# A change to a kernel

A Trainium2 kernel in Tile for eight cores. Each change is traced through the code before it is run; then its result is given, and at the end why.

## The inputs

From the reference program:

~~~python
kernel_name = 'mk_adaln_ffn_d1_seqx_r4_062ded'
~~~

The reference program's inputs, by name, type and shape, before any split over the cores:

~~~text
x: bfloat16 [64, 64, 256]
cond_8: bfloat16 [64, 8]
L0_cond_W_base: bfloat16 [256, 256]
L0_cond_b_base: bfloat16 [256]
L0_cond_As: bfloat16 [8, 16, 256]
L0_cond_Bs: bfloat16 [8, 256, 16]
L0_ffn_gate_w: bfloat16 [8, 256]
L0_ffn_w_gate: bfloat16 [8, 256, 352]
L0_ffn_w_up: bfloat16 [8, 256, 352]
L0_ffn_w_down: bfloat16 [8, 352, 256]
L0_ffn_sw_gate: bfloat16 [256, 704]
L0_ffn_sw_up: bfloat16 [256, 704]
L0_ffn_sw_down: bfloat16 [704, 256]
~~~

## The kernel

This version passes the check below.

~~~python
import concourse.bass as bass
import concourse.tile as tile
from concourse import mybir
from concourse.libnrt import (
    PhysicalAddress,
    get_dma_mask_from_physical,
    logical_to_physical_core_id,
)
BF = mybir.dt.bfloat16
F32 = mybir.dt.float32
ACT = mybir.ActivationFunctionType
OP = mybir.AluOpType
AX = mybir.AxisListType
ET = mybir.EngineType
C = 56
LIMIT = C
GDT = F32
EULER = 2.718281828459045
NC8 = [list(range(8))]
def input_shard_spec():
    ax = ("core_a", "core_b", "hbm")
    return {"x": (ax, None, None), "cond_8": (ax, None)}
def kernel(tc, ins, outs):
    nc = tc.nc
    out = outs[0].rearrange("b s d -> (b s) d")
    x = ins["x"].rearrange("b s d -> (b s) d")
    with (
        tc.sbuf_pool(name="const", bufs=1) as cp,
        tc.sbuf_pool(name="work", bufs=3) as wp,
        tc.psum_pool(name="ps", bufs=1) as pp,
        tc.manual_schedule(engines={ET.PE, ET.Activation, ET.DVE, ET.Pool}),
    ):
        ident = cp.tile([128, 128], BF, name="ident")
        nc.gpsimd.memset(ident[:], 1.0)
        nc.gpsimd.affine_select(out=ident[:], in_=ident[:], compare_op=OP.is_equal, fill=0.0, base=0, pattern=[[1, 128]], channel_multiplier=-1)
        xs = cp.tile([128, 4, 256], BF, name="xs")
        nc.sync.dma_start(out=xs[:, 0:2], in_=x[0:256].rearrange("(t p) d -> p t d", p=128))
        nc.scalar.dma_start(out=xs[:, 2:4], in_=x[256:512].rearrange("(t p) d -> p t d", p=128))
        wb = cp.tile([128, 2, 256], BF, name="wb")
        nc.scalar.dma_start(out=wb[:], in_=ins["L0_cond_W_base"].rearrange("(k p) c -> p k c", p=128))
        As = cp.tile([128, 256], BF, name="As")
        nc.sync.dma_start(out=As[:], in_=ins["L0_cond_As"].rearrange("e r c -> (e r) c"))
        Bs = cp.tile([128, 2, 8, 16], BF, name="Bs")
        for k in range(2):
            nc.sync.dma_start(out=Bs[:, k], in_=ins["L0_cond_Bs"][:, k * 128:(k + 1) * 128, :].rearrange("e o r -> o e r"))
        cw = cp.tile([8, 8], BF, name="cw")
        nc.gpsimd.dma_start(out=cw[:], in_=ins["cond_8"][:, :])
        gw = cp.tile([8, 256], BF, name="gw")
        nc.gpsimd.dma_start(out=gw[:], in_=ins["L0_ffn_gate_w"][:, :])
        bb = cp.tile([128, 2], BF, name="bb")
        nc.gpsimd.dma_start(out=bb[:], in_=ins["L0_cond_b_base"].rearrange("(k p) -> p k", p=128))
        swg = cp.tile([128, 2, 704], BF, name="swg")
        nc.sync.dma_start(out=swg[:], in_=ins["L0_ffn_sw_gate"].rearrange("(k p) f -> p k f", p=128))
        swu = cp.tile([128, 2, 704], BF, name="swu")
        nc.sync.dma_start(out=swu[:], in_=ins["L0_ffn_sw_up"].rearrange("(k p) f -> p k f", p=128))
        wg = cp.tile([128, 8, 2, 384], BF, name="wg")
        wu = cp.tile([128, 8, 2, 384], BF, name="wu")
        wd = cp.tile([128, 8, 3, 256], BF, name="wd")
        swd = cp.tile([128, 6, 256], BF, name="swd")
        for e in range(8):
            nc.sync.dma_start(out=wg[:, e, :, 0:352], in_=ins["L0_ffn_w_gate"][e].rearrange("(k p) f -> p k f", p=128))
            nc.sync.dma_start(out=wu[:, e, :, 0:352], in_=ins["L0_ffn_w_up"][e].rearrange("(k p) f -> p k f", p=128))
            nc.sync.dma_start(out=wd[:, e, 0:2], in_=ins["L0_ffn_w_down"][e, 0:256].rearrange("(k p) d -> p k d", p=128))
            nc.sync.dma_start(out=wd[0:96, e, 2], in_=ins["L0_ffn_w_down"][e, 256:352])
        nc.sync.dma_start(out=swd[:, 0:5], in_=ins["L0_ffn_sw_down"][0:640, :].rearrange("(k p) d -> p k d", p=128))
        nc.sync.dma_start(out=swd[64:128, 5], in_=ins["L0_ffn_sw_down"][640:704, :])
        warm = cp.tile([128, 512], BF, name="warm")
        nc.vector.memset(warm[:], 0.0)
        lut = cp.tile([128, 1], F32, name="lut")
        nc.scalar.activation(lut[:], warm[:, 0:1], ACT.Silu)
        two8 = cp.tile([8, 8], BF, name="two8")
        nc.gpsimd.tensor_scalar(out=two8[:], in0=ident[0:8, 0:8], scalar1=2.0, scalar2=None, op0=OP.mult)
        one = cp.tile([128, 1], BF, name="one")
        nc.gpsimd.memset(one[:], 1.0)
        io8 = cp.tile([128, 8], F32, name="io8")
        nc.gpsimd.iota(io8[:], pattern=[[1, 8]], base=0, channel_multiplier=0, allow_small_or_imprecise_dtypes=True)
        ut = cp.tile([128, 128], BF, name="ut")
        nc.gpsimd.memset(ut[:], 1.0)
        nc.gpsimd.affine_select(out=ut[:], in_=ut[:], compare_op=OP.is_gt, fill=0.0, base=0, pattern=[[1, 128]], channel_multiplier=-1)
        iof = cp.tile([128, C], F32, name="iof")
        nc.gpsimd.iota(iof[:], pattern=[[1, C]], base=1, channel_multiplier=0, allow_small_or_imprecise_dtypes=True)
        ioc = cp.tile([128, C], BF, name="ioc")
        nc.gpsimd.tensor_copy(ioc[:], iof[:])
        cwx = cp.tile([8, 8, 16], BF, name="cwx")
        nc.gpsimd.tensor_copy(cwx[:], cw[:].unsqueeze(2).to_broadcast([8, 8, 16]))
        sid = cp.tile([128, 1], F32, name="sid")
        nc.gpsimd.iota(sid[:], pattern=[[0, 1]], base=1, channel_multiplier=1, allow_small_or_imprecise_dtypes=True)
        nc.gpsimd.tensor_scalar(out=sid[64:128], in0=sid[64:128], scalar1=-64.0, scalar2=None, op0=OP.add)
        ee = cp.tile([128, 32], F32, name="ee")
        nc.gpsimd.memset(ee[:], EULER)
        bbf = cp.tile([128, 2], F32, name="bbf")
        nc.gpsimd.tensor_copy(bbf[:], bb[:])
        ggb = [cp.tile([128, 3, 2, 64], BF, name=f"ggb{i}") for i in range(4)]
        for i in range(4):
            nc.vector.memset(ggb[i][:], 0.0)
        gs = [cp.tile([128, 512], BF, name=f"gs{j}") for j in range(6)]
        nc.vector.memset(gs[5][0:64], 0.0)
        nc.vector.memset(swd[0:64, 5], 0.0)
        for w in (wg, wu):
            nc.gpsimd.memset(w[:, :, :, 352:384], 0.0)
        swt = cp.tile([128, 2, 2, 64], BF, name="swt")
        nc.gpsimd.tensor_copy(swt[:, :, 0], swg[:, :, 640:704])
        nc.gpsimd.tensor_copy(swt[:, :, 1], swu[:, :, 640:704])
        res = cp.tile([128, 4, 256], F32, name="res")
        pK = pp.tile([128, 512], F32, name="pK", tag="po", bufs=2)
        for _ in range(5):
            nc.tensor.matmul(pK[:], warm[:, 0:128], warm[:], start=True, stop=True)
        xT = cp.tile([128, 2, 512], BF, name="xT")
        def x_transpose(c):
            pX = pp.tile([128, 512], BF, name="pX", tag="pg", bufs=2)
            for t in range(4):
                nc.tensor.transpose(pX[:, t * 128:(t + 1) * 128], xs[:, t, c * 128:(c + 1) * 128], ident[:])
            nc.vector.tensor_copy(xT[:, c], pX[:])
        WT = [cp.tile([128, 2, 128], BF, name=f"WT{m}") for m in range(2)]
        def w_transpose(m):
            pW = pp.tile([128, 2, 128], BF, name="pW", tag="pW")
            for c in range(2):
                nc.tensor.transpose(pW[:, c], wb[:, m, c * 128:(c + 1) * 128], ident[:])
            nc.scalar.copy(WT[m][:], pW[:])
        x_transpose(0)
        pA = pp.tile([128, 2, 128], BF, name="pA", tag="pA")
        for c in range(2):
            nc.tensor.transpose(pA[:, c], As[:, c * 128:(c + 1) * 128], ident[:])
        AT = cp.tile([128, 2, 128], BF, name="AT")
        nc.scalar.copy(AT[:], pA[:])
        x_transpose(1)
        w_transpose(0)
        pS = pp.tile([128, 8], F32, name="pS", tag="pu", bufs=2)
        wx = cp.tile([128, 8], F32, name="wx")
        nc.tensor.matmul(pS[:], cwx[:].rearrange("p e r -> p (e r)"), two8[:], start=True, stop=True)
        nc.vector.tensor_copy(wx[:], pS[:])
        pH = pp.tile([128, 512], F32, name="pH", tag="pg", bufs=2)
        for c in range(2):
            nc.tensor.matmul(pH[:], AT[:, c], xT[:, c], start=(c == 0), stop=(c == 1))
        w_transpose(1)
        pB = pp.tile([128, 2, 128], BF, name="pB", tag="pu", bufs=2)
        for c in range(2):
            nc.tensor.transpose(pB[:, c], Bs[:, c].rearrange("p e r -> p (e r)"), ident[:])
        BT = cp.tile([128, 2, 128], BF, name="BT")
        nc.scalar.copy(BT[:], pB[:])
        hr = [slice(0, 256), slice(256, 512)]
        hs = [cp.tile([128, 256], BF, name=f"hs{h}") for h in range(2)]
        for h in range(2):
            nc.vector.tensor_tensor(
                out=hs[h][:].rearrange("p (b s) -> p b s", b=4),
                in0=pH[:, hr[h]].rearrange("p (b s) -> p b s", b=4),
                in1=wx[:, 4 * h:4 * h + 4].unsqueeze(2).to_broadcast([128, 4, 64]),
                op=OP.mult,
            )
        xp = cp.tile([128, 2, 512], BF, name="xp")
        pY = [[pp.tile([128, 256], F32, name=f"pY{m}{h}", tag=("po", "pu")[m], bufs=2) for h in range(2)] for m in range(2)]
        pG = pp.tile([128, 2, 8], BF, name="pG", tag="pA")
        for c in range(2):
            nc.tensor.transpose(pG[:, c], gw[:, c * 128:(c + 1) * 128], ident[0:8, 0:8])
        gT = cp.tile([128, 2, 8], BF, name="gT")
        for h in range(2):
            for m in range(2):
                for c in range(2):
                    nc.tensor.matmul(pY[m][h][:], WT[m][:, c], xT[:, c, hr[h]], start=(c == 0), stop=False)
            for m in range(2):
                nc.tensor.matmul(pY[m][h][:], BT[:, m], hs[h][:], start=False, stop=True)
                if m:
                    nc.vector.tensor_scalar(out=xp[:, m, hr[h]], in0=pY[m][h][:], scalar1=bbf[:, m:m + 1], scalar2=None, op0=OP.add)
                else:
                    nc.scalar.activation(xp[:, m, hr[h]], pY[m][h][:], ACT.Identity, bias=bbf[:, m:m + 1])
            if h == 0:
                nc.scalar.copy(gT[:], pG[:])
        lg = cp.tile([128, 4, 8], F32, name="lg")
        mx = cp.tile([128, 4, 8], F32, name="mx")
        mask = cp.tile([128, 32], BF, name="mask")
        qc = cp.tile([128, 2, 4, 8], BF, name="qc")
        q, comb = qc[:, 0], qc[:, 1]
        ex = cp.tile([128, 4, 8], F32, name="ex")
        em = cp.tile([128, 4, 8], F32, name="em")
        pL = pp.tile([128, 4, 8], F32, name="pL", tag="pA")
        def logits(ts):
            for t in ts:
                for c in range(2):
                    nc.tensor.matmul(pL[:, t], xp[:, c, t * 128:(t + 1) * 128], gT[:, c], start=(c == 0), stop=(c == 1))
        def top2():
            nc.vector.tensor_copy(lg[:], pL[:])
            ix = cp.tile([128, 4, 8], mybir.dt.uint32, name="ix")
            for t in range(4):
                nc.vector.max(mx[:, t], lg[:, t])
            for t in range(4):
                nc.vector.max_index(ix[:, t], mx[:, t], lg[:, t])
            ixf = cp.tile([128, 4, 2], F32, name="ixf")
            nc.vector.tensor_copy(ixf[:], ix[:, :, 0:2])
            mk2 = cp.tile([128, 2, 4, 8], F32, name="mk2")
            for j in range(2):
                nc.vector.tensor_tensor(
                    out=mk2[:, j], in0=io8[:].unsqueeze(1).to_broadcast([128, 4, 8]),
                    in1=ixf[:, :, j:j + 1].to_broadcast([128, 4, 8]), op=OP.is_equal)
            nc.vector.tensor_tensor(out=mask[:], in0=mk2[:, 0].rearrange("p t e -> p (t e)"), in1=mk2[:, 1].rearrange("p t e -> p (t e)"), op=OP.add)
        def slots():
            pP = pp.tile([128, 32], F32, name="pP", tag="pA")
            nc.tensor.matmul(pP[:], ut[:], mask[:], start=True, stop=True)
            nc.vector.scalar_tensor_tensor(out=q.rearrange("p t e -> p (t e)"), in0=pP[:], scalar=1.0, in1=mask[:], op0=OP.add, op1=OP.mult)
        def weights_exp():
            ls = cp.tile([128, 4, 8], F32, name="ls")
            nc.gpsimd.tensor_tensor(out=ls[:], in0=lg[:], in1=mx[:, :, 0:1].to_broadcast([128, 4, 8]), op=OP.subtract)
            nc.gpsimd.tensor_tensor(out=ex[:].rearrange("p t e -> p (t e)"), in0=ee[:], in1=ls[:].rearrange("p t e -> p (t e)"), op=OP.pow)
            nc.gpsimd.tensor_tensor(out=em[:].rearrange("p t e -> p (t e)"), in0=ex[:].rearrange("p t e -> p (t e)"), in1=mask[:], op=OP.mult)
            nc.gpsimd.tensor_copy(res[:], xs[:])
        def weights():
            Z = cp.tile([128, 4], F32, name="Z")
            nc.vector.tensor_reduce(out=Z[:], in_=ex[:], axis=AX.X, op=OP.add)
            den = cp.tile([128, 4], F32, name="den")
            nc.vector.tensor_reduce(out=den[:], in_=em[:], axis=AX.X, op=OP.add)
            nc.vector.scalar_tensor_tensor(out=den[:], in0=Z[:], scalar=1e-20, in1=den[:], op0=OP.mult, op1=OP.add)
            nc.vector.reciprocal(den[:], den[:])
            nc.vector.scalar_tensor_tensor(out=comb, in0=em[:], scalar=2.5, in1=den[:].unsqueeze(2).to_broadcast([128, 4, 8]), op0=OP.mult, op1=OP.mult)
        xk = cp.tile([128, 4, 256], BF, name="xk")
        def tokmajor():
            pT = pp.tile([128, 4, 256], BF, name="pT", tag="pW")
            for t in range(4):
                for c in range(2):
                    nc.tensor.transpose(pT[:, t, c * 128:(c + 1) * 128], xp[:, c, t * 128:(t + 1) * 128], ident[:])
            nc.scalar.copy(xk[:], pT[:])
        def shared_glu(j):
            if j == 5:
                pg = pp.tile([128, 512], F32, name="pg", tag="pg", bufs=2)
                for c in range(2):
                    nc.tensor.matmul(pg[:], swt[:, c].rearrange("p a f -> p (a f)"), xp[:, c], start=(c == 0), stop=(c == 1))
                sg = wp.tile([128, 512], BF, name="sg", tag="sg")
                nc.scalar.activation(sg[64:128], pg[0:64], ACT.Silu)
                nc.vector.tensor_tensor(out=gs[5][64:128], in0=pg[64:128], in1=sg[64:128], op=OP.mult)
                return
            w = slice(j * 128, (j + 1) * 128)
            pg = pp.tile([128, 512], F32, name="pg", tag="pg", bufs=2)
            pu = pp.tile([128, 512], F32, name="pu", tag="pu", bufs=2)
            rs = [slice(0, 512)] if j else [slice(0, 256), slice(256, 512)]
            for i, r in enumerate(rs):
                for c in range(2):
                    nc.tensor.matmul(pg[:, r], swg[:, c, w], xp[:, c, r], start=(c == 0), stop=(c == 1))
                for c in range(2):
                    nc.tensor.matmul(pu[:, r], swu[:, c, w], xp[:, c, r], start=(c == 0), stop=(c == 1))
                if j == 0 and i == 0:
                    logits(range(4))
            if j == 0:
                top2()
            sg = wp.tile([128, 512], BF, name="sg", tag="sg")
            nc.scalar.activation(sg[:], pg[:], ACT.Silu)
            nc.vector.tensor_tensor(out=gs[j][:], in0=pu[:], in1=sg[:], op=OP.mult)
        S = [cp.tile([128, 8, C], BF, name=f"S{t}") for t in range(4)]
        xg = [cp.tile([128, 2, 8, 2, C], BF, name=f"xg{g}") for g in range(2)]
        def select(t):
            nc.vector.tensor_tensor(out=S[t][:], in0=ioc[:].unsqueeze(1).to_broadcast([128, 8, C]),
                                    in1=q[:, t].unsqueeze(2).to_broadcast([128, 8, C]), op=OP.is_equal)
        def gather(t):
            for c in range(2):
                pX2 = pp.tile([128, 8, C], GDT, name="pX2", tag="pA" if c else "pW")
                nc.tensor.matmul(pX2[:].rearrange("p e c -> p (e c)"), xk[:, t, c * 128:(c + 1) * 128], S[t][:].rearrange("p e c -> p (e c)"), start=True, stop=True)
                dst = xg[t // 2][:, c, :, t % 2, :]
                if c and t != 1:
                    nc.vector.tensor_copy(dst, pX2[:])
                else:
                    nc.scalar.copy(dst, pX2[:])
        Y = [cp.tile([128, 8, 256], BF, name=f"Y{g}") for g in range(2)]
        ST = [cp.tile([128, 8, 128], BF, name=f"ST{g}") for g in range(2)]
        live = {}
        def glu(g, e):
            pg = pp.tile([128, 3, 2 * C], F32, name="pg", tag="pg", bufs=2)
            pu = pp.tile([128, 3, 2 * C], F32, name="pu", tag="pu", bufs=2)
            for w, p in ((wg, pg), (wu, pu)):
                for j in range(3):
                    for c in range(2):
                        nc.tensor.matmul(p[:, j], w[:, e, c, j * 128:(j + 1) * 128], xg[g][:, c, e].rearrange("p t c -> p (t c)"), start=(c == 0), stop=(c == 1))
            sg = wp.tile([128, 3, 2 * C], BF, name="sgr", tag="sgr")
            nc.scalar.activation(sg[:], pg[:], ACT.Silu)
            gg = ggb[e % 4]
            nc.vector.tensor_tensor(out=gg[:, :, :, 0:C], in0=pu[:].rearrange("p j (t c) -> p j t c", t=2), in1=sg[:].rearrange("p j (t c) -> p j t c", t=2), op=OP.mult)
            live[g, e] = gg
        def down(g, e):
            gg = live.pop((g, e))
            po = pp.tile([128, 256], F32, name="poy", tag="po", bufs=2)
            for j in range(3):
                m = 128 if j < 2 else 96
                nc.tensor.matmul(po[:], gg[:m, j].rearrange("p t c -> p (t c)"), wd[:m, e, j], start=(j == 0), stop=(j == 2))
            nc.scalar.copy(Y[g][:, e], po[:])
        qcT = cp.tile([64, 128], BF, name="qcT")
        qd = tc.dram_tile([64, 128], BF, name="qd")
        qb = [cp.tile([128, 2, 1024], BF, name=f"qb{g}") for g in range(2)]
        def spread():
            pQ = pp.tile([64, 128], BF, name="pQ", tag="pA")
            nc.tensor.transpose(pQ[:], qc[:].rearrange("p a t e -> p (a t e)"), ident[:])
            nc.scalar.copy(qcT[:], pQ[:])
            nc.sync.dma_start(out=qd[:, :], in_=qcT[:])
            for t in range(4):
                r = slice((t % 2) * 64, (t % 2) * 64 + 64)
                src = qd[:, :].rearrange("(a t e) k -> t a (e k)", a=2, t=4)[t]
                nc.sync.dma_start(out=qb[t // 2][r], in_=src.unsqueeze(0).to_broadcast([64, 2, 1024]))
        def scatter(g, h):
            r = slice(h * 512, (h + 1) * 512)
            nc.vector.scalar_tensor_tensor(out=ST[g][:].rearrange("p e k -> p (e k)")[:, r], in0=qb[g][:, 0, r], scalar=sid[:, 0:1], in1=qb[g][:, 1, r], op0=OP.is_equal, op1=OP.mult)
        over = cp.tile([1, 1], mybir.dt.int32, name="over")
        def count():
            pN = pp.tile([1, 32], F32, name="pN", tag="po", bufs=2)
            nc.tensor.matmul(pN[:], one[:], mask[:], start=True, stop=True)
            nc.vector.tensor_reduce(out=over[:], in_=pN[:], axis=AX.X, op=OP.max)
        def overflow():
            co = cp.tile([128, 4, 8], F32, name="co")
            nc.vector.scalar_tensor_tensor(out=co[:], in0=q, scalar=float(C), in1=comb, op0=OP.is_gt, op1=OP.mult)
            go = cp.tile([128, 3, 512], BF, name="go")
            with tc.For_i(0, 8) as e:
                with tc.For_i(0, 3) as j:
                    pg = pp.tile([128, 512], F32, name="pgo", tag="pg", bufs=2)
                    pu = pp.tile([128, 512], F32, name="puo", tag="pu", bufs=2)
                    for w, p in ((wg, pg), (wu, pu)):
                        for c in range(2):
                            nc.tensor.matmul(p[:], w[:, bass.ds(e, 1), c, bass.ds(j * 128, 128)], xp[:, c], start=(c == 0), stop=(c == 1))
                    sg = wp.tile([128, 512], BF, name="sgo", tag="sg")
                    nc.scalar.activation(sg[:], pg[:], ACT.Silu)
                    nc.vector.tensor_tensor(out=go[:, bass.ds(j, 1)], in0=pu[:], in1=sg[:], op=OP.mult)
                with tc.For_i(0, 4) as t:
                    po = pp.tile([128, 256], F32, name="poo", tag="po", bufs=2)
                    for j in range(3):
                        m = 128 if j < 2 else 96
                        nc.tensor.matmul(po[:], go[:m, j, bass.ds(t * 128, 128)], wd[:m, bass.ds(e, 1), j], start=(j == 0), stop=(j == 2))
                    nc.vector.scalar_tensor_tensor(out=res[:, bass.ds(t, 1)], in0=po[:], scalar=co[:, bass.ds(t, 1), bass.ds(e, 1)], in1=res[:, bass.ds(t, 1)], op0=OP.mult, op1=OP.add)
        pC = {}
        fin = [cp.tile([128, 256], BF, name=f"fin{t}") for t in range(4)]
        recv = [cp.tile([128, 8, 256], BF, name=f"recv{t}") for t in range(4)]
        def shared_mm(t, r):
            pD = pp.tile([128, 256], F32, name="pD", tag="po", bufs=2)
            for j in range(6):
                nc.tensor.matmul(pD[:, r], gs[j][:, t * 128:(t + 1) * 128], swd[:, j, r], start=(j == 0), stop=(j == 5))
            return pD
        full = slice(0, 256)
        def shared_first(t):
            pD = shared_mm(t, full)
            nc.vector.tensor_tensor(out=res[:, t], in0=pD[:], in1=res[:, t], op=OP.add)
        def shared_last(t, r):
            pD = shared_mm(t, r)
            nc.vector.tensor_tensor(out=fin[t][:, r], in0=pD[:, r], in1=res[:, t, r], op=OP.add)
        def combine(g):
            for tt in range(2):
                pC[2 * g + tt] = pp.tile([128, 256], F32, name=f"pC{tt}", tag="pA" if tt else "pW")
            for e in range(8):
                for tt in range(2):
                    r = slice(tt * 64, (tt + 1) * 64)
                    nc.tensor.matmul(pC[2 * g + tt][:], ST[g][r, e], Y[g][r, e], start=(e == 0), stop=(e == 7))
        def routed_add(t, dst):
            nc.vector.tensor_tensor(out=dst, in0=pC[t][:], in1=res[:, t], op=OP.add)
        n_eng = 8
        pieces = [(0, slice(0, 128)), (1, slice(0, 128)), (2, slice(0, 64)), (2, slice(64, 128)), (3, slice(0, 128))]
        def exchange(cc, ids):
            for arm in tc.SwitchCoreId([ET.Pool], n=512):
                rank = arm.logical % 8
                root = logical_to_physical_core_id((arm.logical - rank) % 128, arm.node_id_4 & 1, trn_type="TRN2")
                pa = PhysicalAddress.from_phys(root)
                reach = get_dma_mask_from_physical(arm.pa.phys, root)
                eng = [i for i in range(16) if reach >> i & 1][:n_eng]
                for i in ids:
                    t, r = pieces[i]
                    cc.remote_dma(recv[t][r, rank], fin[t][r], remote_sem=cc.sems[i], local_sem=cc.sems[5],
                                  pid=pa.pnc, routing_id=pa.rid, dma_engine_mask=sum(1 << i for i in eng))
                    if rank == 0:
                        cc.wait_inc(cc.sems[i], 8 * n_eng, acquire=[recv[t][r]])
                if ids[-1] == 4:
                    cc.wait_inc(cc.sems[5], 5 * n_eng, acquire_for_writing=[f[:] for f in fin], block_collective=True)
            for arm in tc.SwitchCoreId([ET.SP], n=512):
                if arm.logical % 8 == 0:
                    for i in ids:
                        t, r = pieces[i]
                        nc.sync.dma_start(out=out.rearrange("(r t p) d -> t p r d", r=8, p=128)[t][r], in_=recv[t][r])
        with tc.collective(replica_groups=NC8, shared_outs=[r[:] for r in recv], sems=6) as cc:
            shared_glu(0)
            weights_exp()
            shared_glu(1)
            tokmajor()
            slots()
            select(0)
            shared_glu(2)
            select(1)
            shared_glu(3)
            count()
            gather(0)
            shared_glu(4)
            gather(1)
            shared_glu(5)
            glu(0, 0)
            glu(0, 1)
            weights()
            down(0, 0)
            glu(0, 2)
            down(0, 1)
            spread()
            select(2)
            glu(0, 3)
            down(0, 2)
            select(3)
            gather(2)
            glu(0, 4)
            down(0, 3)
            gather(3)
            shared_first(0)
            shared_first(1)
            worst = nc.values_load(over[0:1, 0:1], min_val=0, max_val=128)
            with tc.If(worst > LIMIT):
                overflow()
            glu(0, 5)
            down(0, 4)
            glu(0, 6)
            down(0, 5)
            glu(0, 7)
            down(0, 6)
            scatter(0, 0)
            glu(1, 0)
            down(0, 7)
            scatter(0, 1)
            glu(1, 1)
            down(1, 0)
            glu(1, 2)
            down(1, 1)
            combine(0)
            routed_add(0, fin[0][:])
            routed_add(1, fin[1][:])
            exchange(cc, [0, 1])
            for e in range(3, 8):
                glu(1, e)
                down(1, e - 1)
                if e in (4, 5):
                    scatter(1, e - 4)
            shared_first(2)
            down(1, 7)
            combine(1)
            routed_add(2, fin[2][:])
            routed_add(3, res[:, 3])
            shared_last(3, full)
            exchange(cc, [2, 3, 4])
~~~

## The check

Each version is built for the chip and then run in the instruction-level simulator with its race detector on. The run must end, and the outputs must be finite and agree with the reference within bounds. A version can fail by a data race, a semaphore race, a deadlock, NaN or inf, wrong values, a read of memory that it has not written, or a refusal by the build. The simulator fills memory that was never written with NaN and refuses most reads of bytes that still belong to an earlier tile. Tile gives a tile its slot at its first write; tiles of one tag take their slots in the order in which the code first writes them, while other ready work may be reordered; a deadlock over slots is found when the kernel is built.

## Change 1, to the kernel above

~~~diff
--- before.py
+++ after.py
@@ -13,8 +13,8 @@
 AX = mybir.AxisListType
 ET = mybir.EngineType
 C = 56
-LIMIT = C
-GDT = F32
+CP = 100
+CO = CP - C
 EULER = 2.718281828459045
 NC8 = [list(range(8))]
 def input_shard_spec():
@@ -79,18 +79,21 @@
         nc.gpsimd.affine_select(out=ut[:], in_=ut[:], compare_op=OP.is_gt, fill=0.0, base=0, pattern=[[1, 128]], channel_multiplier=-1)
         iof = cp.tile([128, C], F32, name="iof")
         nc.gpsimd.iota(iof[:], pattern=[[1, C]], base=1, channel_multiplier=0, allow_small_or_imprecise_dtypes=True)
-        ioc = cp.tile([128, C], BF, name="ioc")
-        nc.gpsimd.tensor_copy(ioc[:], iof[:])
+        ioc = [cp.tile([128, C], BF, name=f"ioc{i}") for i in range(2)]
+        nc.gpsimd.tensor_copy(ioc[0][:], iof[:])
+        nc.gpsimd.tensor_scalar(out=ioc[1][:], in0=iof[:], scalar1=-1.0, scalar2=C + 1.0, op0=OP.mult, op1=OP.add)
         cwx = cp.tile([8, 8, 16], BF, name="cwx")
         nc.gpsimd.tensor_copy(cwx[:], cw[:].unsqueeze(2).to_broadcast([8, 8, 16]))
         sid = cp.tile([128, 1], F32, name="sid")
         nc.gpsimd.iota(sid[:], pattern=[[0, 1]], base=1, channel_multiplier=1, allow_small_or_imprecise_dtypes=True)
-        nc.gpsimd.tensor_scalar(out=sid[64:128], in0=sid[64:128], scalar1=-64.0, scalar2=None, op0=OP.add)
+        nc.gpsimd.tensor_scalar(out=sid[64:128], in0=sid[64:128], scalar1=-1.0, scalar2=C + 65.0, op0=OP.mult, op1=OP.add)
+        gate = cp.tile([128, 1], F32, name="gate")
+        nc.gpsimd.memset(gate[:], 1.0)
         ee = cp.tile([128, 32], F32, name="ee")
         nc.gpsimd.memset(ee[:], EULER)
         bbf = cp.tile([128, 2], F32, name="bbf")
         nc.gpsimd.tensor_copy(bbf[:], bb[:])
-        ggb = [cp.tile([128, 3, 2, 64], BF, name=f"ggb{i}") for i in range(4)]
+        ggb = [cp.tile([128, 3, CO + 64], BF, name=f"ggb{i}") for i in range(4)]
         for i in range(4):
             nc.vector.memset(ggb[i][:], 0.0)
         gs = [cp.tile([128, 512], BF, name=f"gs{j}") for j in range(6)]
@@ -102,6 +105,8 @@
         nc.gpsimd.tensor_copy(swt[:, :, 0], swg[:, :, 640:704])
         nc.gpsimd.tensor_copy(swt[:, :, 1], swu[:, :, 640:704])
         res = cp.tile([128, 4, 256], F32, name="res")
+        xg = [cp.tile([128, 2, 8, CP], BF, name=f"xg{g}") for g in range(2)]
+        nc.gpsimd.memset(xg[0][:, :, :, C:CP], 0.0)
         pK = pp.tile([128, 512], F32, name="pK", tag="po", bufs=2)
         for _ in range(5):
             nc.tensor.matmul(pK[:], warm[:, 0:128], warm[:], start=True, stop=True)
@@ -201,6 +206,7 @@
             nc.gpsimd.tensor_tensor(out=ls[:], in0=lg[:], in1=mx[:, :, 0:1].to_broadcast([128, 4, 8]), op=OP.subtract)
             nc.gpsimd.tensor_tensor(out=ex[:].rearrange("p t e -> p (t e)"), in0=ee[:], in1=ls[:].rearrange("p t e -> p (t e)"), op=OP.pow)
             nc.gpsimd.tensor_tensor(out=em[:].rearrange("p t e -> p (t e)"), in0=ex[:].rearrange("p t e -> p (t e)"), in1=mask[:], op=OP.mult)
+            nc.gpsimd.memset(xg[1][:, :, :, C:CP], 0.0)
             nc.gpsimd.tensor_copy(res[:], xs[:])
         def weights():
             Z = cp.tile([128, 4], F32, name="Z")
@@ -243,40 +249,41 @@
             nc.scalar.activation(sg[:], pg[:], ACT.Silu)
             nc.vector.tensor_tensor(out=gs[j][:], in0=pu[:], in1=sg[:], op=OP.mult)
         S = [cp.tile([128, 8, C], BF, name=f"S{t}") for t in range(4)]
-        xg = [cp.tile([128, 2, 8, 2, C], BF, name=f"xg{g}") for g in range(2)]
         def select(t):
-            nc.vector.tensor_tensor(out=S[t][:], in0=ioc[:].unsqueeze(1).to_broadcast([128, 8, C]),
+            nc.vector.tensor_tensor(out=S[t][:], in0=ioc[t % 2][:].unsqueeze(1).to_broadcast([128, 8, C]),
                                     in1=q[:, t].unsqueeze(2).to_broadcast([128, 8, C]), op=OP.is_equal)
         def gather(t):
             for c in range(2):
-                pX2 = pp.tile([128, 8, C], GDT, name="pX2", tag="pA" if c else "pW")
+                pX2 = pp.tile([128, 8, C], F32, name="pX2", tag="pA" if c else "pW")
                 nc.tensor.matmul(pX2[:].rearrange("p e c -> p (e c)"), xk[:, t, c * 128:(c + 1) * 128], S[t][:].rearrange("p e c -> p (e c)"), start=True, stop=True)
-                dst = xg[t // 2][:, c, :, t % 2, :]
-                if c and t != 1:
-                    nc.vector.tensor_copy(dst, pX2[:])
+                if t % 2:
+                    dst = xg[t // 2][:, c, :, CO:CP]
+                    nc.vector.tensor_tensor(out=dst, in0=pX2[:], in1=dst, op=OP.add)
                 else:
-                    nc.scalar.copy(dst, pX2[:])
+                    nc.scalar.copy(xg[t // 2][:, c, :, 0:C], pX2[:])
         Y = [cp.tile([128, 8, 256], BF, name=f"Y{g}") for g in range(2)]
         ST = [cp.tile([128, 8, 128], BF, name=f"ST{g}") for g in range(2)]
         live = {}
         def glu(g, e):
-            pg = pp.tile([128, 3, 2 * C], F32, name="pg", tag="pg", bufs=2)
-            pu = pp.tile([128, 3, 2 * C], F32, name="pu", tag="pu", bufs=2)
+            pg = pp.tile([128, 3, CP], F32, name="pg", tag="pg", bufs=2)
+            pu = pp.tile([128, 3, CP], F32, name="pu", tag="pu", bufs=2)
             for w, p in ((wg, pg), (wu, pu)):
                 for j in range(3):
                     for c in range(2):
-                        nc.tensor.matmul(p[:, j], w[:, e, c, j * 128:(j + 1) * 128], xg[g][:, c, e].rearrange("p t c -> p (t c)"), start=(c == 0), stop=(c == 1))
-            sg = wp.tile([128, 3, 2 * C], BF, name="sgr", tag="sgr")
+                        nc.tensor.matmul(p[:, j], w[:, e, c, j * 128:(j + 1) * 128], xg[g][:, c, e], start=(c == 0), stop=(c == 1))
+            sg = wp.tile([128, 3, CP], BF, name="sgr", tag="sgr")
             nc.scalar.activation(sg[:], pg[:], ACT.Silu)
             gg = ggb[e % 4]
-            nc.vector.tensor_tensor(out=gg[:, :, :, 0:C], in0=pu[:].rearrange("p j (t c) -> p j t c", t=2), in1=sg[:].rearrange("p j (t c) -> p j t c", t=2), op=OP.mult)
+            nc.vector.tensor_tensor(out=gg[:, :, 0:CP], in0=pu[:], in1=sg[:], op=OP.mult)
             live[g, e] = gg
         def down(g, e):
             gg = live.pop((g, e))
             po = pp.tile([128, 256], F32, name="poy", tag="po", bufs=2)
             for j in range(3):
                 m = 128 if j < 2 else 96
-                nc.tensor.matmul(po[:], gg[:m, j].rearrange("p t c -> p (t c)"), wd[:m, e, j], start=(j == 0), stop=(j == 2))
+                a = gg[:m, j, 0:64]
+                two = bass.AP(a.tensor, a.offset, [a.ap[0], (CO, 2), (1, 64)])
+                nc.tensor.matmul(po[:], two, wd[:m, e, j], start=(j == 0), stop=(j == 2))
             nc.scalar.copy(Y[g][:, e], po[:])
         qcT = cp.tile([64, 128], BF, name="qcT")
         qd = tc.dram_tile([64, 128], BF, name="qd")
@@ -295,12 +302,18 @@
             nc.vector.scalar_tensor_tensor(out=ST[g][:].rearrange("p e k -> p (e k)")[:, r], in0=qb[g][:, 0, r], scalar=sid[:, 0:1], in1=qb[g][:, 1, r], op0=OP.is_equal, op1=OP.mult)
         over = cp.tile([1, 1], mybir.dt.int32, name="over")
         def count():
-            pN = pp.tile([1, 32], F32, name="pN", tag="po", bufs=2)
-            nc.tensor.matmul(pN[:], one[:], mask[:], start=True, stop=True)
-            nc.vector.tensor_reduce(out=over[:], in_=pN[:], axis=AX.X, op=OP.max)
+            pN = pp.tile([1, 48], F32, name="pN", tag="po", bufs=2)
+            nc.tensor.matmul(pN[:, 0:32], one[:], mask[:], start=True, stop=True)
+            for i in range(2):
+                nc.tensor.matmul(pN[:, 32:48], one[:], mask[:].rearrange("p (g i e) -> p i g e", i=2, e=8)[:, i], start=(i == 0), stop=(i == 1))
+            top = cp.tile([1, 2], F32, name="top")
+            nc.vector.tensor_reduce(out=top[:, 0:1], in_=pN[:, 0:32], axis=AX.X, op=OP.max)
+            nc.vector.tensor_reduce(out=top[:, 1:2], in_=pN[:, 32:48], axis=AX.X, op=OP.max)
+            nc.vector.scalar_tensor_tensor(out=over[:], in0=top[:, 0:1], scalar=float(CO), in1=top[:, 1:2], op0=OP.add, op1=OP.max)
         def overflow():
+            nc.vector.memset(gate[:], 0.0)
             co = cp.tile([128, 4, 8], F32, name="co")
-            nc.vector.scalar_tensor_tensor(out=co[:], in0=q, scalar=float(C), in1=comb, op0=OP.is_gt, op1=OP.mult)
+            nc.vector.tensor_copy(co[:], comb)
             go = cp.tile([128, 3, 512], BF, name="go")
             with tc.For_i(0, 8) as e:
                 with tc.For_i(0, 3) as j:
@@ -341,7 +354,7 @@
                     r = slice(tt * 64, (tt + 1) * 64)
                     nc.tensor.matmul(pC[2 * g + tt][:], ST[g][r, e], Y[g][r, e], start=(e == 0), stop=(e == 7))
         def routed_add(t, dst):
-            nc.vector.tensor_tensor(out=dst, in0=pC[t][:], in1=res[:, t], op=OP.add)
+            nc.vector.scalar_tensor_tensor(out=dst, in0=pC[t][:], scalar=gate[:, 0:1], in1=res[:, t], op0=OP.mult, op1=OP.add)
         n_eng = 8
         pieces = [(0, slice(0, 128)), (1, slice(0, 128)), (2, slice(0, 64)), (2, slice(64, 128)), (3, slice(0, 128))]
         def exchange(cc, ids):
@@ -396,8 +409,8 @@
             gather(3)
             shared_first(0)
             shared_first(1)
-            worst = nc.values_load(over[0:1, 0:1], min_val=0, max_val=128)
-            with tc.If(worst > LIMIT):
+            worst = nc.values_load(over[0:1, 0:1], min_val=0, max_val=256)
+            with tc.If(worst > CP):
                 overflow()
             glu(0, 5)
             down(0, 4)
~~~

### Trace

1. Hunks in order.
 - Constants: `LIMIT` and `GDT` leave; `CP = 100` and `CO = 44` arrive.
 - `ioc` becomes two tables; `sid[64:128]` is remapped; `gate` is set to 1.0; `ggb` becomes `[128, 3, 108]`.
 - `xg` becomes `[128, 2, 8, 100]`, is declared earlier, and Pool zeroes columns 56:100 (`xg[0]` early, `xg[1]` in `weights_exp`).
 - `select` takes `ioc[t % 2]`; `gather` adds odd tiles into 44:100.
 - `glu` works on 100 columns; `down` uses a hand-built stationary pattern.
 - `count` adds pair sums in `pN` columns 32:48; `overflow` zeroes `gate` and takes all of `comb`.
 - `routed_add` multiplies by `gate`; the test is `worst > CP`.

2. Names. `GDT` was read only in `gather`, now `F32`; `LIMIT` only in the `If`, now `CP`. `ioc[:]` was read only in `select`, now indexed. No stale name remains.

3. Column map. `iof` holds 1..56. `ioc[1]` is -iof+57, so 56, 55, ..., 1, all exact in bf16. An odd tile's matmul column i holds slot 56-i and lands at column 44+i, so slot s sits at column 100-s. An even tile's slot s sits at column s-1. Do they collide? Even occupies 0..n0-1 and odd 100-n1..99; they are disjoint exactly when n0+n1 <= 100. Each side also needs n <= 56.

4. Does the test cover both limits? `over` is max(top0 + 44, top1): top0 = 56 gives 100, not above `CP`; 57 gives 101, above. A pair sum of 101 also exceeds. The largest value is max(172, 256) = 256, which matches `max_val=256`.

5. Pair sums in `pN`. Mask column is t*8+e. Pattern `"p (g i e) -> p i g e"` with i=2, e=8 gives g=2, t = 2g+i. Slice i is [128, 2, 8], 16 columns. The first trip has start=True and the second adds, giving n(2g)+n(2g+1). Does the second group's start harm columns 0:32? The Trainium skill's PSUM page says the first flag clears bits of the whole bank, not data; group one is finished, so its values stay. Columns 32:48 have set bits when i=1 arrives, so it adds.
 The output is [1, 16] against a moving [128, 2, 8]. Element counts agree, and `overflow` in the printed kernel feeds a 3-D moving `wd[:m, bass.ds(e, 1), j]` into a 2-D `po`, so rank alone does not refuse it.

6. Could DVE reduce `pN[:, 0:32]` while PE writes 32:48 of the same bank? The matmuls precede the reduces in the code, and Tile serializes same-bank pairs of two engines within one tensor. `top` is written in both halves before `over` reads it. Each `top` and `over` operand sits on partition 0.

7. Who writes `xg` before each read? `gather(0)` on ACT writes 0:56; Pool wrote 56:100. `gather(1)` reads `dst` 44:100: columns 44..55 from ACT, 56..99 from Pool. Both writers precede it in code, so dependencies order them. The same holds for `xg[1]`: memset in `weights_exp`, then `gather(2)`, then `gather(3)`. Each c has its own columns, so c=0 and c=1 are independent. `glu` then reads 0:100, all written.
 The add has one PSUM input (`pX2`) and one SBUF input, within VectorE's single PSUM tensor input. In-place, same pattern, element by element. Where one side is zero, the sum is an exact bf16 value.

8. Slots of `pW` and `pA`. `gather(1)` c=0 waits for ACT's copy of `gather(0)` c=0, and DVE now releases both odd tiles. Every wait points backward in code order, and no tag's order moved. No cycle forms.

9. `glu`: `pg` is 3*100*4 = 1200 bytes, inside one 2 KiB bank. Groups j=0,1,2 run one after another, so each start clears bits of finished groups only.

10. `down`. `a = gg[:m, j, 0:64]` has offset j*108; the pattern keeps the partition dim and adds (44, 2), (1, 64). First block: columns 0..63. Second: 44..107, whose last element is 107 of 108, inside the row for j=0, 1 and 2. Columns 100..107 come from the memset of `ggb` and are never rewritten, as `glu` writes 0:100.
 Does a later step run into another partition? 44 is a column step, which the SBUF page allows; only whole-row steps mislead. It is a read, so overlap needs no order. A 3-D stationary also occurs in `overflow` (`w[:, bass.ds(e, 1), c, ...]`). The start is j*216 bytes, element aligned. Count 2*64 = 128 matches `po`'s partitions. Fast weight load with two blocks: the Trainium skill does not say anything against this shape; 32-column chunks divide each 64 block.

11. `Y` against `ST`. Row p < 64 is column p, slot p+1, and `sid` is p+1. Row p >= 64 is column p-20, slot 120-p; `sid` = -(p+1)+121 = 120-p. Check p=64: column 44, slot 56, `sid` 56. p=119: column 99, slot 1, `sid` 1.
 Rows 56..63 carry odd-tile data: `sid` is 57..64, which no even `q` reaches without overflow, so `ST` is 0 there. Row 120 has `sid` 0, which equals `q` of every unchosen token. Does that leak? `comb` is 0 there because `em` is `ex` times `mask`, and `Y` row 120 is column 100, zero. Rows 121..127 have negative `sid`. No leak.
 Even rows 44..55 with odd data in them meet `ST` 0, since no even slot lives there.

12. Overflow branch. `gate` becomes 0 before `routed_add` reads it; all terms go through `co` into `res`. The abandoned `pC` is finite, so 0 times it is 0. `comb` is written by `weights()` earlier. `co` is float32 as before, and a pointer scalar `gate[:, 0:1]` sits beside one PSUM input and one SBUF input starting at partition 0.
 Without overflow `gate` is Pool's 1.0 and `routed_add` is the old sum. `fin` and the exchange semaphores keep their counts.

13. Space. `xg` falls from 3584 to 3200 bytes each, `ggb` from 768 to 648; the additions are small. No pressure arises.

14. Weighing. No fault was found. The riskiest access is the overlapping stationary in `down`; `ggb` sized `CO + 64` with its memset closes it. Remaining doubt lies in the builder's acceptance of that pattern and of the 3-D moving mask. The forecast is that the version passes.

Verdict before the run: it passes the check (chance of passing: 85 in 100).

### Result

The version was refused by the build.

~~~text
AssertionError: matmul: the stationary operand (lhsT) lowers to [[324, 128], [44, 2], [1, 64]], which must be a [K, M] pattern with exactly one free dimension (got 3 dims including the partition dim); slice or rearrange lhsT so its free dims merge (the compiler back end: "RHS AP can only have one free dimension")
~~~

## Trying a fix

The message prints the pattern `two` of `down`. `ggb` rows hold 3 * 108 = 324 elements, hence [324, 128]; `bass.AP` adds (CO, 2) = [44, 2] and [1, 64]. A stationary operand must have one free dimension. A block of 64 columns followed by one starting at 44 is no single step, so the two dimensions cannot merge. Step 10's comparison with `overflow` fails: there `bass.ds(e, 1)` has size 1 and drops out.

The repair must supply 128 evenly spaced stationary columns while `xg`, `pg` and `pu` keep 100. `glu` is the place: two products copy columns 0:56 and 44:100 into the blocks of a `[128, 3, 2, 64]` buffer, which merge. Row 64+i still holds column 44+i, as `sid` expects. No other stationary operand has this slip.

~~~diff
--- before.py
+++ after.py
@@ -94,5 +94,5 @@
         bbf = cp.tile([128, 2], F32, name="bbf")
         nc.gpsimd.tensor_copy(bbf[:], bb[:])
-        ggb = [cp.tile([128, 3, CO + 64], BF, name=f"ggb{i}") for i in range(4)]
+        ggb = [cp.tile([128, 3, 2, 64], BF, name=f"ggb{i}") for i in range(4)]
         for i in range(4):
             nc.vector.memset(ggb[i][:], 0.0)
@@ -275,5 +275,7 @@
             nc.scalar.activation(sg[:], pg[:], ACT.Silu)
             gg = ggb[e % 4]
-            nc.vector.tensor_tensor(out=gg[:, :, 0:CP], in0=pu[:], in1=sg[:], op=OP.mult)
+            for t in range(2):
+                r = slice(t * CO, t * CO + C)
+                nc.vector.tensor_tensor(out=gg[:, :, t, 0:C], in0=pu[:, :, r], in1=sg[:, :, r], op=OP.mult)
             live[g, e] = gg
         def down(g, e):
@@ -282,7 +284,5 @@
             for j in range(3):
                 m = 128 if j < 2 else 96
-                a = gg[:m, j, 0:64]
-                two = bass.AP(a.tensor, a.offset, [a.ap[0], (CO, 2), (1, 64)])
-                nc.tensor.matmul(po[:], two, wd[:m, e, j], start=(j == 0), stop=(j == 2))
+                nc.tensor.matmul(po[:], gg[:m, j].rearrange("p t c -> p (t c)"), wd[:m, e, j], start=(j == 0), stop=(j == 2))
             nc.scalar.copy(Y[g][:, e], po[:])
         qcT = cp.tile([64, 128], BF, name="qcT")
~~~

The two 64-column blocks now lie side by side, so the stationary merges to [1, 128]. Rows 56..63 and 120..127 come from the memset and stay zero; `ST` is zero where a shared column belongs to the other tile. Each `ggb` grows from 648 to 768 bytes, its size before the change. The calls before `down(0, 0)`, `count` included, had already been accepted at the call. The remaining risk lies in later code such as `overflow` and the gated `routed_add`; a pass is likely. Chance of passing: 88 in 100.

The patched version passed the check.

The run confirms the cause and that `count` and the gated `routed_add` build and pass; the patched version was not run on a chip. The patch cures the fault. It gives up the compact `ggb` and the single product in `glu`; columns 44:56 are multiplied twice. "The repair must supply 128 evenly spaced stationary columns" is too strong: two matmuls of 64 columns into halves of `po` would also have one free dimension each, untested.

## Why change 1 failed

Two free dimensions of an operand merge only if the outer step equals the inner count times the inner step; a dimension of size 1 does not count. The builder demands this of the stationary operand, as its message says. Before the change `gg[:m, j].rearrange("p t c -> p (t c)")` met it: the blocks lay 64 apart and held 64 columns each, so they merged into 128.

On a chip. The build refuses this version, so no program exists and nothing reaches a chip.

The trace in hindsight. Step 10 went wrong. It visited the right line, `two = bass.AP(...)`, and checked the bounds, the partition step, the alignment and the count 2 * 64 = 128, but not whether the two free dimensions merge. It accepted the rank by likening it to `w[:, bass.ds(e, 1), c, bass.ds(j * 128, 128)]` in `overflow`, which is no precedent for two dimensions of sizes 2 and 64. The diff's removed line, which flattened the same operand, was the hint. The step's remark on fast weight load was wrong too: the Trainium skill's TensorE page gives that load a single step between columns and derives the step between its 32-column chunks from it, and a pattern that jumps back from column 63 to column 44 has no such single step. Its words "only whole-row steps mislead" are too narrow as well: by the skill's SBUF page a run past the end of the row also stays in its partition. The bounds that the step checked exclude that here.

Step 5 leaned on a moving operand with a size-1 dimension in the same way. There the outcome was harmless: the patched version keeps the [128, 2, 8] mask and passes. Step 14 named the stationary operand as the riskiest access and closed it with the size of `ggb`; it did list the builder's acceptance of the pattern as a remaining doubt, but still forecast a pass.

To carry over. When a change gives a matmul a new stationary operand, whether sliced, rearranged or built by hand, check that its free dimensions merge into one (outer step = inner count times inner step), ignoring dimensions of size 1.
